# A change to a kernel

A Trainium2 kernel in raw Bass. Each change is traced through the code before it is run; then its result is given, and at the end why.

## The inputs

From the reference program:

~~~python
kernel_name = 'mk_adaln_attn_ffn_d2_seqx_r8_2a09cc'
~~~

The reference program's inputs, by name, type and shape:

~~~text
x: float32 [32, 32, 256]
itok_B_1_198: int32 [32]
itok_B_0_7: int32 [32]
cond_1: float32 [32, 1]
itok_Bx257_0_4111: int32 [32, 257]
itok_B_37_3939: int32 [32]
L0_cond_weights: float32 [200, 32, 32]
L0_attn_ln_g: float32 [256]
L0_attn_ln_b: float32 [256]
L0_attn_Wq: float32 [256, 256]
L0_attn_bq: float32 [256]
L0_attn_Wk: float32 [256, 256]
L0_attn_bk: float32 [256]
L0_attn_Wv: float32 [256, 256]
L0_attn_bv: float32 [256]
L0_attn_Wo: float32 [256, 256]
L0_attn_bo: float32 [256]
L0_cond2_Wg: float32 [256, 1024]
L0_cond2_Wu: float32 [256, 1024]
L0_cond2_Wd: float32 [1024, 256]
L0_cond2_Ag: float32 [8, 256, 16]
L0_cond2_Bg: float32 [8, 16, 1024]
L0_cond2_Au: float32 [8, 256, 16]
L0_cond2_Bu: float32 [8, 16, 1024]
L0_cond2_Ad: float32 [8, 1024, 16]
L0_cond2_Bd: float32 [8, 16, 256]
L0_ffn_w_gate: float32 [1024, 256]
L0_ffn_w_up: float32 [1024, 256]
L0_ffn_w_down: float32 [256, 1024]
L1_cond_Wq: float32 [256, 256]
L1_cond_Wk: float32 [256, 256]
L1_cond_Wv: float32 [256, 256]
L1_cond_Wo: float32 [256, 256]
L1_attn_Wq: float32 [256, 256]
L1_attn_Wk: float32 [256, 256]
L1_attn_Wv: float32 [256, 256]
L1_attn_Wo: float32 [256, 256]
L1_attn_bank_weights: float32 [16, 4]
L1_attn_memories: float32 [4, 16, 16, 16]
L1_attn_memory_norms: float32 [4, 16, 16]
L1_cond2_Wq: float32 [256, 256]
L1_cond2_Wk: float32 [128, 256]
L1_cond2_Wv: float32 [128, 256]
L1_cond2_Wo: float32 [256, 256]
L1_cond2_q_norm_scale: float32 [32]
L1_cond2_k_norm_scale: float32 [32]
L1_cond2_k_blocks: float32 [4112, 4, 16, 32]
L1_cond2_v_blocks: float32 [4112, 4, 16, 32]
L1_ffn_Wr: float32 [16, 256]
L1_ffn_bias: float32 [16]
L1_ffn_Wg: float32 [16, 256, 128]
L1_ffn_Wu: float32 [16, 256, 128]
L1_ffn_Wd: float32 [16, 128, 256]
L1_ffn_sWg: float32 [256, 128]
L1_ffn_sWu: float32 [256, 128]
L1_ffn_sWd: float32 [128, 256]
~~~

## The kernel

This version passes the check below. Parts that the changes do not touch are left out, as marked.

~~~python
import itertools
from contextlib import ExitStack
import numpy as np
import concourse.bass as bass
from concourse import mybir
F32 = mybir.dt.float32
F32R = mybir.dt.float32r
I32 = mybir.dt.int32
U32 = mybir.dt.uint32
ALU = mybir.AluOpType
ACT = mybir.ActivationFunctionType
AXX = mybir.AxisListType.X
# ... lines 13 to 16 left out
NT = T // P
# ... lines 18 to 82 left out
def layout(i):
# ... lines 84 to 87 left out
    f["mix_table"] = i["L0_cond_weights"].reshape(-1, 32)
# ... lines 89 to 161 left out
def program(nc, small_at, x_tok_d, x_feat_d, mix_table, small_d, ints_d, wA_d, wB_d, wF_d, wG_d, wL_d, wP_d,
# ... lines 163 to 167 left out
    with ExitStack() as ctx:
        sems = {}
        def sem(name):
            if name not in sems:
                sems[name] = ctx.enter_context(nc.semaphore(name))
            return sems[name]
# ... lines 174 to 208 left out
        mix_w = cut(work, 12288, 256).rearrange("p (g f) -> p g f", g=NT)
# ... lines 210 to 220 left out
        mix_rows = int_buf(NT)
# ... lines 222 to 262 left out
        class Attention:
# ... lines 264 to 273 left out
            def wait(self, engine, name, count):
                engine.wait_ge(self.s(name), count + (0 if self.biased else ATT_TOTAL[name]))
# ... lines 276 to 561 left out
        class Gated:
# ... lines 563 to 589 left out
            def count(self, name, n):
                for layer in self.earlier:
                    n += (4 if name in ("out", "x_hi", "x_lo") else
                          layer.n_splits if name in ("gu_hi", "gu_lo", "dn_hi", "dn_lo") else
                          0 if name in ("z_done", "z_ready", "z_hi", "z_lo", "zd_ready", "sum_done") else layer.n_units)
                return n
            def wait(self, engine, name, n):
                engine.wait_ge(self.s(name), self.count(name, n))
# ... lines 598 to 1413 left out
        def page_scalar(act):
# ... lines 1415 to 1491 left out
            for b in range(B):
# ... lines 1493 to 1502 left out
                if b == 24:
                    act.wait_ge(sem("route_logit"), 5)
                    nc.scalar.activation(logit[:, PART[0]], ps[:, LOGIT_BANK, D:D + 5 * NE].rearrange("p (g e) -> p g e", e=NE), ACT.Copy)\
# ... lines 1506 to 1527 left out
        def after(n, t=work, top=[r0 + 704]):
# ... lines 1529 to 1531 left out
        PART = (slice(0, 5), slice(5, NT))
        part_len = [s.stop - s.start for s in PART]
        own = after(2 * part_len[0] * NE).rearrange("p (c g e) -> p c g e", c=2, e=NE)
        before = after(P)
# ... lines 1536 to 1541 left out
        rows_of = [rows_both[:, c] for c in range(2)]
# ... lines 1543 to 1595 left out
        def route_half(dve, h):
            tt, ts, stt = nc.vector.tensor_tensor, nc.vector.tensor_scalar, nc.vector.scalar_tensor_tensor
            reduce = nc.vector.tensor_reduce
            g, n_part = PART[h], part_len[h]
# ... lines 1600 to 1729 left out
                yield
            else:
                done(tt(second_delta, ahead[1], known, ALU.subtract))
                settled()
                done(tt(later, later, over_experts(second_delta), ALU.mult))
                settled()
                done(tt(place[:, g], place[:, g], later, ALU.add))
            settled()
            done(tt(own[:, :, 0:n_part], place[:, g].unsqueeze(1).to_broadcast([P, 2, n_part, NE]), pick[:, :, g], ALU.mult))
            yield
            settled()
            done(reduce(placef[:, :, g], own[:, :, 0:n_part], AXX, ALU.add))
            yield
            settled()
            nc.vector.tensor_copy(placei[:, :, g], placef[:, :, g]).then_inc(sem("route_place"), 1)
            state["route_step"] = step[0]
        def first_columns(dve):
            for c in range(2):
                nc.vector.tensor_copy(rows_of[c][:, :, D + 1].bitcast(I32), token_id[:, c * NT:(c + 1) * NT])\
                    .then_inc(sem("route_step1"), 1)
            for c in range(2):
                nc.vector.tensor_tensor(rows_of[c][:, PART[0], D], rst[:, PART[0], c], rst[:, PART[0], 4], ALU.mult)\
                    .then_inc(sem("route_step1"), 1)
        def route_vector(dve):
            for _ in state["first_half"]:
                pass
            for _ in route_half(dve, 1):
                pass
        def over_vector(dve):
            tt, ts = nc.vector.tensor_tensor, nc.vector.tensor_scalar
            step = [state["route_step"]]
            def link(ins):
                ins.then_inc(sem("route_step1"), 1)
                step[0] += 1
                dve.wait_ge(sem("route_step1"), step[0])
            by_tile = lambda a: a.unsqueeze(1).to_broadcast([P, NOVER, NE])
            number = ebase[:, 0:NOVER].unsqueeze(2).to_broadcast([P, NOVER, NE])
            link(tt(tiles[1], tiles[1], tiles[0], ALU.subtract))
            link(nc.vector.scalar_tensor_tensor(ahead[1], ahead[1], upto[0][:, NE - 1:NE], ahead[0], ALU.add, ALU.subtract))
            link(nc.vector.scalar_tensor_tensor(upto[1], tiles[1], float(P), ahead[1], ALU.mult, ALU.add))
            yield
            link(tt(over_oh, by_tile(ahead[0]), number, ALU.is_le))
            yield
            for edge, sign in ((upto[0], ALU.subtract), (ahead[1], ALU.add), (upto[1], ALU.subtract)):
                link(tt(over_b, by_tile(edge), number, ALU.is_le))
                link(tt(over_oh, over_oh, over_b, sign))
                yield
            link(tt(over_t, over_oh, by_tile(const("e16")), ALU.mult))
            yield
            link(nc.vector.tensor_reduce(jw, over_t, AXX, ALU.add))
            link(ts(jw, jw, float(P), const("slot_at"), ALU.mult, ALU.add))
            nc.vector.tensor_copy(over_w, jw).then_inc(sem("route_place"), 1)
        PIECES = (slice(0, 1), slice(1, 6), slice(6, NE), slice(NE, N_TILE))
        def tile_x(t):
            return x_tile[:, t, :]
        def tile_w(t):
            return w_low[:, t, :] if t < LOW else w_high[:, t - LOW, :] if t < NE else w_over[t - NE]
        def experts_tensor(pe):
            def turn(t):
                pe.wait_ge(sem(f"x_read{sum(t >= piece.start for piece in PIECES) - 1}"), 16)
                if t >= 2:
                    pe.wait_ge(sem("tile_x"), t - 1)
                for k in range(KC):
                    tr = nc.tensor.transpose(ps[:, 6 + t % 2, k * P:(k + 1) * P], tile_x(t)[:, k * P:(k + 1) * P], ident)
                tr.then_inc(sem("tile_turned"), 1)
            def gate_up(t):
                pe.wait_ge(sem("tile_x"), t + 1)
                if t >= NE:
                    pe.wait_ge(sem(f"w_over{(t - NE) % 3}"), 16 * ((t - NE) // 3 + 1))
                if t >= 2:
                    pe.wait_ge(sem("tile_h"), t - 1)
                for m in range(2):
                    for k in range(KC):
                        mm = nc.tensor.matmul(ps[:, t % 2, m * P:(m + 1) * P], tile_w(t)[:, (2 * m + k) * P:(2 * m + k + 1) * P],
                                              x_turned[:, t % 2, k * P:(k + 1) * P], start=(k == 0), stop=(k == KC - 1))
                mm.then_inc(sem("tile_gu"), 1)
            def down(t):
                pe.wait_ge(sem("tile_h"), t + 1)
                if t >= 2:
                    pe.wait_ge(sem("tile_y"), t - 1)
# ... lines 1810 to 1820 stand in the diff
                    down(t - 2)
            for q in range(4):
                pe.wait_ge(sem("chosen_sum"), q + 1)
                for k in range(KC):
                    for g in (2 * q, 2 * q + 1):
                        tr = nc.tensor.transpose(ps[:, 2 * q + k, (g % 2) * P:(g % 2 + 1) * P], chosen[:, g, 0, k * P:(k + 1) * P],
                                                 ident)
                tr.then_inc(sem("chosen_turned"), 1)
        def experts_vector(dve):
            def keep_x(t):
                dve.wait_ge(sem("tile_turned"), t + 1)
                if t >= 2:
                    dve.wait_ge(sem("tile_gu"), t - 1)
                nc.vector.tensor_copy(x_turned[:, t % 2, :], ps[:, 6 + t % 2, 0:D]).then_inc(sem("tile_x"), 1)
            def hidden(t):
                dve.wait_ge(sem("tile_act"), t + 1)
                if t >= 2:
                    dve.wait_ge(sem("tile_down"), t - 1)
                nc.vector.tensor_tensor(unit_h[:, t % 2, :], ps[:, t % 2, P:2 * P], unit[:, t % 2, :], ALU.mult)\
                    .then_inc(sem("tile_h"), 1)
            for t in range(N_TILE + 1):
                if t < N_TILE:
                    keep_x(t)
                if t >= 1:
                    hidden(t - 1)
            for q in range(5):
                if q < 4:
                    g = slice(2 * q, 2 * q + 2)
                    dve.wait_ge(sem(f"chosen{q}"), 16)
                    nc.vector.tensor_tensor(chosen[:, g, 0], chosen[:, g, 0], chosen[:, g, 1], ALU.add).then_inc(sem("chosen_sum"), 1)
                if q >= 1:
                    h = q - 1
                    dve.wait_ge(sem("chosen_turned"), h + 1)
                    to = xT[:, :, h * D:(h + 1) * D]
                    nc.vector.tensor_tensor(to, ps[:, 2 * h:2 * h + 2, 0:D], to, ALU.add).then_inc(sem("ffn_out"), 1)
        def experts_scalar(act):
            for t in range(N_TILE + 1):
                if t < N_TILE:
                    act.wait_ge(sem("tile_gu"), t + 1)
                    if t >= 2:
                        act.wait_ge(sem("tile_h"), t - 1)
                    nc.scalar.activation(unit[:, t % 2, :], ps[:, t % 2, 0:P], ACT.Silu).then_inc(sem("tile_act"), 1)
                if t >= 1:
# ... lines 1864 to 1870 stand in the diff
                        .then_inc(sem("tile_y"), 1)
        def send_half(pool, h):
            if h == 0:
# ... lines 1874 to 1886 stand in the diff
            for t in range(N_TILE):
                pool.wait_ge(sem("tile_y"), t + 1)
                send(chosen_d, by(tile_x(t)[:, D + 1:ROW]), y_tile[:, t % 8, :], None, bounds_check=2 * T - 1, oob_is_err=False)\
                    .then_inc(sem(f"y_sent{t // 4 % 2}"), 16)
        def route_exponents(act, h):
            g = PART[h]
            act.wait_ge(sem(f"route_step{h}"), ROUTE_SHIFTED[h])
            nc.scalar.activation(prb[:, g], prb[:, g], ACT.Exp).then_inc(sem("route_exp"), 1)
            nc.scalar.activation(rst[:, g, 0:2], rst[:, g, 0:2], ACT.Exp).then_inc(sem("route_exp"), 1)
        def keep_rows(act, b):
            act.wait_ge(sem("rows_made"), b + 1)
            for c in range(2):
                nc.scalar.activation(rows_of[c][:, 2 * b:2 * b + 2, 0:D],
                                     ps[:, ROW_BANK[b], :].rearrange("p (g f) -> p g f", g=2), ACT.Copy)\
                    .then_inc(sem("rows_kept"), 1)
        def route_scalar(act):
            keep_rows(act, 1)
            route_exponents(act, 1)
            keep_rows(act, 2)
            keep_rows(act, 3)
        att_a = Attention(xnT, 0, ("mix_out", 0), ("ld_wA", 16), True, xT)
        att_b = Attention(xT, 2048, ("ffn_out", 4), ("ld_late", 48), False, None)
        att_b.first_wait = fold_query
        att_b.beside_tensor = lambda pe, c: lin_query(pe, 0, c)
        att_b.beside_vector = lin_first_vector
        att_b.beside_scalar = lin_first_scalar
        def weights(base, *shapes):
            got = []
            for k, n in shapes:
                got.append(cut(wbig, base, k * n).rearrange("p (k n) -> p k n", k=k))
                base += k * n
            return got
        ag, au, wguA, wdA, bd = weights(0, (KC, P), (KC, P), (2 * KC + 2, HID), (HID // P, D + P), (1, D))
        wguB, wdB = weights(wF_d.shape[1], (2 * KC, HID), (HID // P, D))
        shared = w_high[:, NE - LOW, :]
        wguE, wdE = [shared[:, a:a + n * w].rearrange("p (k n) -> p k n", k=n) for a, n, w in ((0, 2 * KC, P), (2 * D, 1, D))]
        lora = {"first": [ag, au], "down_second": bd[:, 0, :]}
        state = {}
        def prep_vector(first):
            def run(dve, i):
                if "prep" not in state:
                    state["prep"] = prep_run(dve)
                state["prep"](PREP[first + i])
            return run
        def prep_tensor(pe, i):
            if i != SPREAD_UNIT:
                return
            pe.wait_ge(sem("prep_step"), N_SPREAD)
            nc.tensor.transpose(ps[:, 3, 0:B], krow[:, 0:P], ident[0:B, 0:B])
            nc.tensor.matmul(ps[:, 3, B:NGT], last32.rearrange("p q j -> p (q j)"), row("seqdiv"), start=True, stop=True)
            nc.tensor.matmul(ps[:, 3, 64:64 + 3 * B * NWR], row("ones"), spread.rearrange("p k b s -> p (k b s)"),
                             start=True, stop=True).then_inc(sem("prep_spread"), 1)
        def angles_scalar(act, i):
            if i != 15:
                return
            act.wait_ge(sem("prep_step"), N_PREP)
            nc.scalar.activation(sinb.rearrange("p g f -> p (g f)"), ang[:, :], ACT.Sin).then_inc(sem("rope_ready"), 1)
            nc.scalar.activation(cosb.rearrange("p g f -> p (g f)"), angc[:, :], ACT.Sin).then_inc(sem("rope_ready"), 1)
            lin_coef_scalar(act)
        def gather(dst, table, rows, bound=None):
            return nc.gpsimd.indirect_dma_start(
                dst, None, table, bass.IndirectOffsetOnAxis(ap=rows.bitcast(U32), axis=0),
                **({} if bound is None else {"bounds_check": bound, "oob_is_err": False}))
        def cached_rows(pool, i):
            if i == 0:
                pool.wait_ge(sem("ffn_z_done"), 4)
                pool.wait_ge(sem("prep_step"), N_SPREAD + 3)
            for t in range(i * B // UNITS, (i + 1) * B // UNITS):
                gather(kv[:, t, :], cache, key_rowi[:, t:t + 1]).then_inc(sem("cached"), 16)
        ffn_a = Gated([], xT, wguA, wdA, HID // P, ("att_out", 0), "ld_wF", ("att_pv_done", NT), ("att_pv_done", NT),
                      lora=lora, out_to=yT, extra_tensor=prep_tensor, extra_vector=prep_vector(0))
        ffn_b = Gated([ffn_a], yT, wguB, wdB, HID // P, ("ffn_out", 0), "ld_wG", ("ffn_up_done", 15), ("ffn_down_done", 15),
                      add=True, out_to=xT, extra_vector=prep_vector(UNITS), extra_scalar=angles_scalar, extra_gpsimd=cached_rows)
        ffn_a.following, ffn_b.early = ffn_b, 1
        moe = Gated([ffn_a, ffn_b], None, None, wdE, 1, None, "ld_wE", None, None)
        SHARED_BANK, SUM_BANK = ((7, LOGIT_BANK), (3, 2)), ((0, 1), (4, 5))
        def shared_tensor(pe):
            gu = shared_gu.rearrange("p (k m j) -> p k m j", k=KC, m=2)
            def gate_up(n):
                for m in range(2):
                    if SHARED_BANK[n][m] == LOGIT_BANK:
                        pe.wait_ge(sem("route_step1"), ROUTE_BIASED[1])
                    if SHARED_BANK[n][m] == 2:
                        pe.wait_ge(sem("route_place"), 2)
                    for k in range(KC):
                        mm = nc.tensor.matmul(ps[:, SHARED_BANK[n][m], :], gu[:, k, m, :], oT[:, k, n * HALF:(n + 1) * HALF],
                                              start=(k == 0), stop=(k == KC - 1))
                    mm.then_inc(sem("ffn_gate_done" if m == 0 else "ffn_up_done"), 1)
            def down(n):
                moe.wait(pe, "h_ready", n + 1)
                for oc in range(KC):
# ... lines 1978 to 1987 stand in the diff
            next(over)
            next(over)
            for n in range(2):
                moe.wait(dve, "up_done", n + 1)
                moe.wait(dve, "act_ready", n + 1)
                nc.vector.tensor_tensor(hid[:, n, :], ps[:, SHARED_BANK[n][1], :], gated[:, n, :], ALU.mult)\
                    .then_inc(sem("ffn_h_ready"), 1)
                next(over)
                next(over)
            for n in range(2):
                moe.wait(dve, "down_done", n + 1)
                for oc in range(KC):
                    to = xT[:, oc, n * HALF:(n + 1) * HALF]
                    nc.vector.tensor_tensor(to, ps[:, SUM_BANK[n][oc], :], to, ALU.add).then_inc(sem("ffn_out"), 1)
            for _ in over:
                pass
        def shared_scalar(act):
            for n in range(2):
                moe.wait(act, "gate_done", n + 1)
                nc.scalar.activation(gated[:, n, :], ps[:, SHARED_BANK[n][0], :], ACT.Silu).then_inc(sem("ffn_act_ready"), 1)
        block = ctx.enter_context(nc.Block())
        @block.sync
        def _(sp):
            sp.dma_start(ints[:, :], ints_d).then_inc(sem("ld_ints"), 16)
# ... lines 2012 to 2018 stand in the diff
            sp.dma_start(xT.rearrange("p c t -> p (c t)"), x_feat_d).then_inc(sem("ld_x_feat"), 16)
            n = wF_d.shape[1]
            pieces = 3
            cuts = [n * i // pieces for i in range(pieces + 1)]
            for i in range(pieces):
                sp.wait_ge(sem("att_scores_done"), i + 1)
                sp.dma_start(wbig[:, cuts[i]:cuts[i + 1]], wF_d[:, cuts[i]:cuts[i + 1]]).then_inc(sem("ld_wF"), 16)
            sp.wait_ge(sem("att_scores_done"), 4)
            sp.dma_start(wbig[:, n:n + wG_d.shape[1]], wG_d).then_inc(sem("ld_wG"), 16)
            sp.dma_start(wmid[:, 2048:4096], wB_d).then_inc(sem("ld_late"), 16)
            sp.dma_start(wmid[:, 4096:4096 + wL_d.shape[1]], wL_d).then_inc(sem("ld_late"), 16)
            sp.dma_start(wrt[:, :], wR_d).then_inc(sem("ld_late"), 16)
            sp.wait_ge(sem("att_out"), ATT_TOTAL["out"])
            sp.dma_start(sorted_d.rearrange("(t p) f -> p t f", p=P),
                         blank.unsqueeze(1).to_broadcast([P, N_TILE, ROW])).then_inc(sem("sorted_blank"), 16)
            sp.wait_ge(sem("ffn_out"), 8)
            sp.dma_start(wpage, wP_d).then_inc(sem("ld_wP"), 16)
            sp.dma_start(shared_gu, wE_d[NE * P:(NE + 1) * P, 0:2 * D]).then_inc(sem("ld_wP"), 16)
            for n in range(2):
                sp.wait_ge(sem("page_rot"), n + 1)
                sp.wait_ge(sem("page_v_raw"), n + 1)
                sp.dma_start(new_kv[n * HALF:(n + 1) * HALF, :].rearrange("(g p) f -> p g f", p=P),
                             newkv[:, 4 * n:4 * n + 4, :]).then_inc(sem("page_new"), 16)
            sp.wait_ge(sem("lin_scaled"), 16)
            sp.wait_ge(sem("lin_mem"), 4)
            sp.wait_ge(sem("overlay2"), 16 * 10)
            sp.wait_ge(sem("overlay3"), 16 * 10)
# ... lines 2046 to 2052 stand in the diff
            sp.wait_ge(sem("route_place"), 3)
            sp.wait_ge(sem("ffn_out"), moe.count("out", 4))
            for j in range(NOVER):
                if j >= 3:
                    sp.wait_ge(sem(f"w_over{j % 3}"), 16 * (j // 3))
                row = nc.sync.value_load(over_w[0:1, j:j + 1], min_val=0, max_val=NE * P)
                sp.dma_start(w_over[j], wE_d[bass.ds(row, P), :]).then_inc(sem(f"w_over{j % 3}"), 16)
            sp.wait_ge(sem("y_sent0"), 16 * 16)
            sp.wait_ge(sem("y_sent1"), 16 * 15)
            for q in range(4):
                sp.dma_start(chosen[:, 2 * q:2 * q + 2].rearrange("p g c f -> p g (c f)"),
                             chosen_d.rearrange("(g p c) f -> p g (c f)", c=2, p=P)[:, 2 * q:2 * q + 2])\
                    .then_inc(sem(f"chosen{q}"), 16)
            for q in range(4):
                sp.wait_ge(sem("ffn_out"), moe.count("out", 4 + q + 1))
                sp.dma_start(out.rearrange("(c p) t -> p c t", p=P)[:, :, q * D:(q + 1) * D],
                             xT[:, :, q * D:(q + 1) * D]).then_inc(sem("stored"), 16)
            sp.wait_ge(sem("stored"), 64)
        @block.gpsimd
# ... lines 2072 to 2078 stand in the diff
            pool.wait_ge(sem("ffn_down_done"), ffn_b.count("down_done", 16))
            nc.gpsimd.memset(vpar.rearrange("p g a h d -> p (g a h d)"), 0.0).then_inc(sem("zeroed"), 1)
            nc.gpsimd.memset(pdiag.rearrange("p r h q -> p (r h q)"), 0.0).then_inc(sem("zeroed"), 1)
            pool.wait_ge(sem("cached"), 16 * B)
            att_b.gpsimd(pool)
            pool.wait_ge(sem("att_pv_done"), 2 * NT)
            nc.gpsimd.tensor_tensor(token_low, const("token").unsqueeze(1).to_broadcast([P, 3, P]),
                                    const("quad")[:, 0:3].unsqueeze(2).to_broadcast([P, 3, P]), ALU.mult)\
                .then_inc(sem("page_token"), 1)
            nc.gpsimd.tensor_tensor(token_high, const("token"), const("quad")[:, 3:4].to_broadcast([P, P]), ALU.mult)\
                .then_inc(sem("page_token"), 1)
            pool.wait_ge(sem("prep_step"), N_PREP)
            order = [t for q4 in range(B // 4) for t in [B + q4] + list(range(4 * q4, 4 * q4 + 4))]
            pool.wait_ge(sem("page_new"), 32)
            pool.wait_ge(sem("page_rot"), 2)
            for n, t in enumerate(order):
                q4 = n // 5
                if q4 >= 4 and n % 5 == 0:
                    pool.wait_ge(sem(f"overlay{q4 % 4}"), 16 * 5)
                gather(kv[:, t, :], new_kv, new_rowi[:, t:t + 1], T - 1).then_inc(sem(f"overlay{q4 % 4}"), 16)
            send_half(pool, 0)
            send_half(pool, 1)
            experts_gpsimd(pool)
        @block.scalar
        def _(act):
            act.wait_ge(sem("masks"), 1)
            z = zeros.unsqueeze(1).to_broadcast([P, 8, 512])
            nc.scalar.activation(vpar.rearrange("p g a h d -> p g (a h d)"), z, ACT.Copy).then_inc(sem("zeroed"), 1)
            nc.scalar.activation(pdiag.rearrange("p r h q -> p (r h q)").rearrange("p (k x) -> p k x", k=8), z, ACT.Copy)\
                .then_inc(sem("zeroed"), 1)
            for h in range(2):
                act.wait_ge(sem("mix_var"), h + 1)
                nc.scalar.activation(rstd[:, 4 * h:4 * h + 4], rstd[:, 4 * h:4 * h + 4], ACT.Sqrt)\
                    .then_inc(sem("mix_sqrt"), 1)
            att_a.scalar(act)
            ffn_a.scalar(act)
            ffn_b.scalar(act)
            act.wait_ge(sem("ffn_down_done"), ffn_b.count("down_done", 16))
            att_b.scalar(act)
            lin_scalar(act)
            page_scalar(act)
            route_scalar(act)
            shared_scalar(act)
            experts_scalar(act)
        @block.vector
        def _(dve):
            nc.vector.memset(zeros, 0.0).then_inc(sem("masks"), 1)
            dve.wait_ge(sem("ld_ints"), 16)
            nc.vector.scalar_tensor_tensor(mix_rows, ints[:, 0:NT], 32.0, ints[:, ints_d.shape[1] - NT:ints_d.shape[1]],
                                           ALU.mult, ALU.add).then_inc(sem("mix_rows"), 1)
            dve.wait_ge(sem("ld_early"), 16)
            nc.vector.tensor_scalar(admask[:, :], ints[:, 2 * NT:2 * NT + B], const("adapter"), None, ALU.is_equal)\
                .then_inc(sem("masks"), 1)
            nc.vector.memset(blank[:, 0:D + 1], 0.0).then_inc(sem("masks"), 1)
            nc.vector.tensor_copy(blank[:, D + 1:ROW].bitcast(I32), no_token).then_inc(sem("masks"), 1)
            nc.vector.tensor_scalar(temps[:, :], const("temp"), 4.0, 0.25, ALU.min, ALU.mult).then_inc(sem("masks"), 1)
            def mix_moments(pair):
                dve.wait_ge(sem("mixed"), 2 * pair + 2)
                for g in (2 * pair, 2 * pair + 1):
                    nc.vector.bn_stats(stats[:, g, :], ps[:, pair, (g % 2) * D:(g % 2 + 1) * D]).then_inc(sem("mix_moments"), 1)
                for g in (2 * pair, 2 * pair + 1):
                    dve.wait_ge(sem("mix_moments"), 4 * pair + g % 2 + 1)
                    nc.vector.bn_aggr(meanvar[:, g, :], stats[:, g, :]).then_inc(sem("mix_moments"), 1)
            def mix_normalize(h):
                q = slice(4 * h, 4 * h + 4)
                dve.wait_ge(sem("mix_moments"), 8 * h + 8)
                nc.vector.tensor_scalar(rstd[:, q], meanvar[:, q, 1], 1e-5, None, ALU.add).then_inc(sem("mix_var"), 1)
                dve.wait_ge(sem("mix_sqrt"), h + 1)
                nc.vector.reciprocal(rstd[:, q], rstd[:, q]).then_inc(sem("mix_rstd"), 1)
                dve.wait_ge(sem("mix_rstd"), h + 1)
                for g in range(4 * h, 4 * h + 4):
                    nc.vector.tensor_scalar(xn_tok[:, g, :], ps[:, g // 2, (g % 2) * D:(g % 2 + 1) * D],
                                            meanvar[:, g, 0:1], rstd[:, g:g + 1], ALU.subtract, ALU.mult)\
                        .then_inc(sem("mix_norm"), 1)
            def mix_affine(h):
                for c in range(KC):
                    dve.wait_ge(sem("mix_turned"), 2 * h + c + 1)
                    nc.vector.tensor_scalar(xnT[:, c, h * HALF:(h + 1) * HALF], ps[:, 4 + 2 * c + h, :],
                                            const("ln_g")[:, c:c + 1], const("ln_b")[:, c:c + 1], ALU.mult, ALU.add)\
                        .then_inc(sem("mix_out"), 1)
            mix_moments(0)
            mix_moments(1)
            mix_normalize(0)
            mix_moments(2)
            mix_affine(0)
            mix_moments(3)
            mix_normalize(1)
            mix_affine(1)
            att_a.vector(dve)
            dve.wait_ge(sem("masks"), 5)
            ffn_a.vector(dve)
            ffn_b.vector(dve)
            lin_coef(dve)
            keep_fold(dve)
            att_b.vector(dve)
            lin_vector(dve)
            page_vector(dve)
            route_vector(dve)
            shared_vector(dve)
            experts_vector(dve)
        @block.tensor
# ... lines 2180 to 2186 stand in the diff
                                          start=True, stop=True)
                mm.then_inc(sem("mixed"), 1)
            def mix_turn(h):
                for c in range(KC):
                    for g in range(4 * h, 4 * h + 4):
                        pe.wait_ge(sem("mix_norm"), g + 1)
                        tr = nc.tensor.transpose(ps[:, 4 + 2 * c + h, (g % 4) * P:(g % 4 + 1) * P],
                                                 xn_tok[:, g, c * P:(c + 1) * P], ident)
                    tr.then_inc(sem("mix_turned"), 1)
            for g in range(6):
                mix(g)
            pe.wait_ge(sem("ld_early"), 16)
            mix_turn(0)
            mix(6)
            mix(7)
            att_a.second_input = lambda: mix_turn(1)
            att_a.tensor(pe)
            ffn_a.tensor(pe)
            ffn_b.tensor(pe)
            att_b.tensor(pe)
            lin_tensor(pe)
            page_tensor(pe)
            route_tensor(pe)
            shared_tensor(pe)
            experts_tensor(pe)
def kernel(**inputs):
    import concourse.bacc as _bacc
    from concourse.bass_utils import run_bass_kernel_spmd as _run
    nc = _bacc.Bacc("TRN2", target_bir_lowering=False, num_devices=1)
    arrays, args = {}, []
    packed, small_at = layout({k: np.asarray(v) for k, v in inputs.items()})
    for name in ("x_tok", "x_feat", "mix_table", "small", "ints", "wA", "wB", "wF", "wG", "wL", "wP", "cache", "wR", "wE"):
        a = np.ascontiguousarray(packed[name])
        arrays[f"in_{name}_dram"] = a
        args.append(nc.dram_tensor(f"in_{name}_dram", a.shape, mybir.dt.from_np(a.dtype), kind="ExternalInput").ap())
    args.append(nc.dram_tensor("out_0_dram", (D, T), F32, kind="ExternalOutput").ap())
    program(nc, small_at, *args)
    r = _run(nc, [arrays], core_ids=[0])
    return r.results[0]["out_0_dram"].T.reshape(B, S, D)
~~~

## The check

Each version is built for the chip and then run in the instruction-level simulator with its race detector on. The run must end, and the outputs must be finite and agree with the reference within bounds. A version can fail by a data race, a semaphore race, a deadlock, NaN or inf, wrong values, a read of memory that it has not written, or a refusal by the build. The simulator fills memory that was never written with NaN and refuses most reads of bytes that still belong to an earlier tile.

## Change 1, to the kernel above

~~~diff
--- before.py
+++ after.py
@@ -1810,11 +1810,12 @@
                 nc.tensor.matmul(ps[:, 4 + t % 2, 0:D], unit_h[:, t % 2, :], tile_w(t)[:, 2 * D:3 * D], start=True, stop=True)\
                     .then_inc(sem("tile_down"), 1)
             pe.wait_ge(sem("ffn_h_ready"), moe.count("h_ready", 2))
-            pe.wait_ge(sem("ffn_out"), moe.count("out", 4))
-            pe.wait_ge(sem("ld_wE_low"), 16)
             for t in range(N_TILE + 2):
                 if t < N_TILE:
                     turn(t)
+                if t == 1:
+                    pe.wait_ge(sem("ffn_out"), moe.count("out", 4))
+                    pe.wait_ge(sem("ld_wE_low"), 16)
                 if 1 <= t <= N_TILE:
                     gate_up(t - 1)
                 if t >= 2:
@@ -1864,7 +1865,9 @@
                     u = t - 1
                     act.wait_ge(sem("tile_down"), u + 1)
                     if u == 0:
-                        act.wait_ge(sem("sent"), 16 * 2 * NT)
+                        act.wait_ge(sem("rows_moved0"), 32 + 16 * 8)
+                        act.wait_ge(sem("rows_moved1"), 32 + 16 * 4)
+                        act.wait_ge(sem("rows_moved2"), 32 + 16 * 4)
                     if u >= 8 and u % 4 == 0:
                         act.wait_ge(sem(f"y_sent{u // 4 % 2}"), 64 * (u // 8))
                     nc.scalar.activation(y_tile[:, u % 8, :], ps[:, 4 + u % 2, 0:D], ACT.Copy, scale=tile_x(u)[:, D:D + 1])\
@@ -1874,13 +1877,15 @@
                 pool.wait_ge(sem("sorted_blank"), 16)
                 pool.wait_ge(sem("route_step1"), 4)
             pool.wait_ge(sem("route_place"), h + 1)
+            n = 2 * PART[h].start
             for b in range(PART[h].start // 2, (PART[h].stop + 1) // 2):
                 for c in range(2):
                     pool.wait_ge(sem("rows_kept"), 2 * b + c + 1)
                     for g in range(max(2 * b, PART[h].start), min(2 * b + 2, PART[h].stop)):
                         nc.gpsimd.indirect_dma_start(
                             sorted_d, bass.IndirectOffsetOnAxis(ap=placei[:, c, g:g + 1].bitcast(U32), axis=0),
-                            rows_of[c][:, g, :], None).then_inc(sem("sent"), 16)
+                            rows_of[c][:, g, :], None).then_inc(sem(f"rows_moved{(n >= 8) + (n >= 12)}"), 16)
+                        n += 1
         def experts_gpsimd(pool):
             send = nc.gpsimd.indirect_dma_start
             by = lambda rows: bass.IndirectOffsetOnAxis(ap=rows.bitcast(U32), axis=0)
@@ -1978,10 +1983,13 @@
                     mm = nc.tensor.matmul(ps[:, SUM_BANK[n][oc], :], wdE[:, 0, oc * P:(oc + 1) * P], hid[:, n, :], start=True, stop=True)
                 mm.then_inc(sem("ffn_down_done"), 1)
             gate_up(0)
+            pe.wait_ge(sem("rows_moved0"), 32 + 16 * 8)
             gate_up(1)
             pe.wait_ge(sem("rows_kept"), 8)
             pe.wait_ge(sem("ld_wE"), 16)
+            pe.wait_ge(sem("rows_moved1"), 32 + 16 * 4)
             down(0)
+            pe.wait_ge(sem("rows_moved2"), 32 + 16 * 4)
             down(1)
         def shared_vector(dve):
             over = over_vector(dve)
@@ -2012,7 +2020,7 @@
             sp.dma_start(x_tok.rearrange("p g f -> p (g f)"), x_tok_d).then_inc(sem("ld_x_tok"), 16)
             sp.dma_start(small[:, 0:n_early], small_d[:, 0:n_early]).then_inc(sem("ld_early"), 16)
             for pair in range(NT // 2):
-                sp.wait_ge(sem(f"mix_gather{pair}"), 32)
+                sp.wait_ge(sem(f"rows_moved{pair}"), 32)
                 if pair == 1:
                     sp.dma_start(wmid[:, 0:2048], wA_d).then_inc(sem("ld_wA"), 16)
             sp.dma_start(small[:, n_early:], small_d[:, n_early:]).then_inc(sem("ld_small"), 16)
@@ -2046,7 +2054,9 @@
             by_expert = wE_d.rearrange("(e p) f -> p e f", p=P)
             sp.dma_start(w_high, by_expert[:, LOW:NE + 1, :]).then_inc(sem("ld_wE"), 16)
             sp.dma_start(w_low, by_expert[:, 0:LOW, :]).then_inc(sem("ld_wE_low"), 16)
-            sp.wait_ge(sem("sent"), 16 * 2 * NT)
+            sp.wait_ge(sem("rows_moved0"), 32 + 16 * 8)
+            sp.wait_ge(sem("rows_moved1"), 32 + 16 * 4)
+            sp.wait_ge(sem("rows_moved2"), 32 + 16 * 4)
             sp.wait_ge(sem("page_pv"), B // 4)
             for n, t in enumerate(PIECES):
                 sp.dma_start(x_tile[:, t, :], sorted_d.rearrange("(t p) f -> p t f", p=P)[:, t, :]).then_inc(sem(f"x_read{n}"), 16)
@@ -2072,7 +2082,7 @@
         def _(pool):
             pool.wait_ge(sem("mix_rows"), 1)
             for g in range(NT):
-                gather(mix_w[:, g, :], mix_table, mix_rows[:, g:g + 1]).then_inc(sem(f"mix_gather{g // 2}"), 16)
+                gather(mix_w[:, g, :], mix_table, mix_rows[:, g:g + 1]).then_inc(sem(f"rows_moved{g // 2}"), 16)
             att_a.gpsimd(pool)
             ffn_a.gpsimd(pool)
             ffn_b.gpsimd(pool)
@@ -2180,7 +2190,7 @@
         def _(pe):
             pe.wait_ge(sem("ld_x_tok"), 16)
             def mix(g):
-                pe.wait_ge(sem(f"mix_gather{g // 2}"), 32)
+                pe.wait_ge(sem(f"rows_moved{g // 2}"), 32)
                 for j in range(4):
                     q = slice(32 * j, 32 * j + 32)
                     mm = nc.tensor.matmul(ps[q, g // 2, (g % 2) * D:(g % 2 + 1) * D], mix_w[q, g, :], x_tok[q, g, :],
~~~

### Trace

1. The diff, in order.
 - `experts_tensor`: the waits on `ffn_out` and `ld_wE_low` move from before the loop to t == 1, after `turn(1)` and before `gate_up(0)`. This concerns PSUM banks 6, 7 and 0, plus `x_tile`, `x_turned` and `w_low`.
 - `experts_scalar`: the wait on `sent` becomes waits on `rows_moved0` (160), `rows_moved1` (96) and `rows_moved2` (96).
 - `send_half`: a counter `n` selects the semaphore of each indirect send.
 - `shared_tensor`: waits on `rows_moved0`, `rows_moved1` and `rows_moved2` are added around `gate_up(1)`, `down(0)` and `down(1)`.
 - sync: its pair loop uses `rows_moved{pair}`, and the `sent` wait is replaced by three waits.
 - gpsimd and `mix`: `mix_gather{g // 2}` becomes `rows_moved{g // 2}`.

2. Counter in `send_half`. `PART = (slice(0, 5), slice(5, NT))`. NT is 8, as `for q in range(4)` with `g = slice(2 * q, 2 * q + 2)` and `mix(6)`, `mix(7)` agree. For h=0, n starts at 0 and b runs over 0, 1, 2.
 - b=0 sends g 0, 1 for both c, so n is 0..3.
 - b=1 sends g 2, 3, so n is 4..7.
 - b=2 has `range(4, min(6, 5))`, that is g=4 for both c, so n is 8, 9.

 For h=1, n starts at 10 and b runs over 2, 3.
 - b=2 has `range(max(4, 5), 6)`, g=5, so n is 10, 11.
 - b=3 sends g 6, 7, so n is 12..15.

 The sum `(n >= 8) + (n >= 12)` formats as 0, 1 or 2. The counts are eight, four and four sends.

3. Totals. Each of `rows_moved0`, `rows_moved1` and `rows_moved2` first receives two gathers, 32. The final values are 32+128=160, 32+64=96 and 96. `rows_moved3` stays at 32. Every new wait asks for exactly the final total, so no subset of increments can meet it. The Trainium skill's DMA page warns that DMAs in flight on one semaphore make intermediate values meaningless; only complete sums are awaited here.

4. Can a send's increment satisfy a wait for 32 meant for the gathers? On sync, `rows_moved{pair}` is waited on for all four pairs before the `sorted_blank` DMA is issued, and the first send follows `pool.wait_ge(sem("sorted_blank"), 16)`. On tensor, `mix(0)` to `mix(7)` wait before attention, and the sends need `rows_kept`, which comes after `rows_made` from later tensor work. Both waiters have therefore passed 32 before any send is issued. The gathers' increments have also landed by then, since sync saw 32 on each. The reuse is ordered.

5. Does a new wait on tensor close a cycle? `rows_moved0` at 160 needs n=0..7, all in half 0: `route_place` 1, `route_step1` 4, `rows_kept` up to 4.
 - `route_place` 1 comes from the first half of routing, which is exhausted before `shared_vector`.
 - `rows_kept` 4 comes from `keep_rows(act, 1)`, first in `route_scalar`, fed by `rows_made` from `route_tensor`, earlier on tensor.

 The gpsimd queue reaches the sends after the overlay gathers, which depend on page work and not on the shared expert's tensor work. `rows_moved1` also needs `route_place` 2 and `rows_kept` 6; `rows_moved2` needs `rows_kept` 8. These come from `route_vector` and `route_scalar`, both ahead of the shared stage on their queues. `gate_up(1)` already waits for `route_place` 2 before bank 2. None of these producers needs `gate_up(1)`, `down(0)` or `down(1)`. No cycle.

6. Do the tensor waits starve the others? `shared_vector` waits for `up_done` 2 and `down_done`, which arrive later but do arrive. Sync issues `w_high` before its own `rows_moved` waits, so `ld_wE` is not held by them.

7. Moved waits: first trips. t=0 runs `turn(0)` into bank 6. t=1 runs `turn(1)` into bank 7, then both waits, then `gate_up(0)`. t=2 runs `turn(2)`, `gate_up(1)`, `down(0)`. The last trip, t=N_TILE+1, only runs `down(N_TILE - 1)`. The two turns now run without `ffn_out`.

8. Is anyone still on banks 6 and 7? `SHARED_BANK` is `((7, LOGIT_BANK), (3, 2))`; `SUM_BANK` is `((0, 1), (4, 5))`. The adds that `ffn_out` counts read 0, 1, 4 and 5 only. Bank 7 is read by the scalar Silu of n=0, and the logit bank by the vector multiply. The kept wait `moe.count("h_ready", 2)` follows both multiplies, each of which waited for `act_ready`, so those reads are complete. The number of `LOGIT_BANK` is left out, but if it is 6 its reader is that same multiply, and the earlier logit read precedes `ROUTE_BIASED[1]`. Row banks are covered by `rows_kept` 8. The PSUM collision rule in the Trainium skill is per bank and quadrant, and no other engine is left on these two.

9. Bank 0 and the weights: `gate_up(0)` writes `ps[:, 0]`, read by the shared add, and reads `w_low`. Both waits stand before it. `gate_up(1)` on bank 1 and `down` on banks 4 and 5 come later still.

10. Does `keep_x(0)` now write `x_turned` too early? It waits for `tile_turned` and sits after `shared_vector` on the vector queue, which has waited for `down_done` 2; tensor's reads of `oT`, `hid` and `shared_gu` are finished. What the `ld_wE_low` wait implied about others (`lin_scaled`, `lin_mem`, overlays) is still implied by `x_read0`, since sync passed those waits before issuing `x_read0`. The last shared add touches `xT` and sum banks, not bank 6 or `x_turned`. `hidden(0)` depends on `gate_up(0)`, after the waits.

11. Reads of `x_tile`: `turn` keeps `x_read` waits. Sync issues `x_read0` to `x_read3` after all three sends' totals and before its own `ffn_out` wait, so early turns cannot block it. All 16 sends are complete before `sorted_d` is read.

12. `y_tile` reuse: scalar waits for 160, 96 and 96 before u=0, the same 16 sends as 16 * 2 * NT counted. Printed lines retain no use of `sent` or `mix_gather`; left-out lines cannot be judged.

13. Weighing: the riskiest new access is `turn(1)` writing bank 7 before `ffn_out`, closed by the `ffn_h_ready` wait. Next is semaphore reuse, closed by `sorted_blank`. Counts match and no cycle appears. The forecast is that the version runs to the end with correct values.

Verdict before the run: it passes the check (chance of passing: 92 in 100).

### Result

The version passed the check.

## Why change 1 passed

A near version failed with a semaphore race:

~~~text
SemaphoreRace: PE (I-6641) waits for semaphore $127 sent >= 128, which can be met by Pool (I-849) (incremented it to 16), Pool (I-852) (incremented it to 32), Pool (I-856) (incremented it to 48), Pool (I-859) (incremented it to 64), Pool (I-863) (incremented it to 80), Pool (I-866) (incremented it to 96), Pool (I-870) (incremented it to 112), Pool (I-873) (incremented it to 128) and also by Pool (I-856) (incremented it to 48), Pool (I-859) (incremented it to 64), Pool (I-863) (incremented it to 80), Pool (I-866) (incremented it to 96), Pool (I-870) (incremented it to 112), Pool (I-873) (incremented it to 128), Pool (I-877) (incremented it to 144), Pool (I-881) (incremented it to 160): on har [cut]
~~~

From that version to this one (the hunks that bear on the fault; 2 others are left out):

~~~diff
--- before.py
+++ after.py
@@ -1876,4 +1878,5 @@
                 pool.wait_ge(sem("route_step1"), 4)
             pool.wait_ge(sem("route_place"), h + 1)
+            n = 2 * PART[h].start
             for b in range(PART[h].start // 2, (PART[h].stop + 1) // 2):
                 for c in range(2):
@@ -1882,5 +1885,6 @@
                         nc.gpsimd.indirect_dma_start(
                             sorted_d, bass.IndirectOffsetOnAxis(ap=placei[:, c, g:g + 1].bitcast(U32), axis=0),
-                            rows_of[c][:, g, :], None).then_inc(sem("sent"), 16)
+                            rows_of[c][:, g, :], None).then_inc(sem(f"rows_moved{(n >= 8) + (n >= 12)}"), 16)
+                        n += 1
         def experts_gpsimd(pool):
             send = nc.gpsimd.indirect_dma_start
@@ -1980,11 +1984,11 @@
                 mm.then_inc(sem("ffn_down_done"), 1)
             gate_up(0)
-            pe.wait_ge(sem("sent"), 16 * 8)
+            pe.wait_ge(sem("rows_moved0"), 32 + 16 * 8)
             gate_up(1)
             pe.wait_ge(sem("rows_kept"), 8)
             pe.wait_ge(sem("ld_wE"), 16)
-            pe.wait_ge(sem("sent"), 16 * 12)
+            pe.wait_ge(sem("rows_moved1"), 32 + 16 * 4)
             down(0)
-            pe.wait_ge(sem("sent"), 16 * 15)
+            pe.wait_ge(sem("rows_moved2"), 32 + 16 * 4)
             down(1)
         def shared_vector(dve):
@@ -2017,5 +2021,5 @@
             sp.dma_start(small[:, 0:n_early], small_d[:, 0:n_early]).then_inc(sem("ld_early"), 16)
             for pair in range(NT // 2):
-                sp.wait_ge(sem(f"mix_gather{pair}"), 32)
+                sp.wait_ge(sem(f"rows_moved{pair}"), 32)
                 if pair == 1:
                     sp.dma_start(wmid[:, 0:2048], wA_d).then_inc(sem("ld_wA"), 16)
@@ -2077,5 +2083,5 @@
             pool.wait_ge(sem("mix_rows"), 1)
             for g in range(NT):
-                gather(mix_w[:, g, :], mix_table, mix_rows[:, g:g + 1]).then_inc(sem(f"mix_gather{g // 2}"), 16)
+                gather(mix_w[:, g, :], mix_table, mix_rows[:, g:g + 1]).then_inc(sem(f"rows_moved{g // 2}"), 16)
             att_a.gpsimd(pool)
             ffn_a.gpsimd(pool)
@@ -2185,5 +2191,5 @@
             pe.wait_ge(sem("ld_x_tok"), 16)
             def mix(g):
-                pe.wait_ge(sem(f"mix_gather{g // 2}"), 32)
+                pe.wait_ge(sem(f"rows_moved{g // 2}"), 32)
                 for j in range(4):
                     q = slice(32 * j, 32 * j + 32)
~~~

The fragile place is the set of tensor waits that count sends partway. The near version had `pe.wait_ge(sem("sent"), 16 * 8)` while all 16 sends incremented `sent`. The message lists two sets of eight increments that reach 128: Pool I-849 to I-873, and I-856 to I-881, which leaves out I-849 and I-852. So 128 does not say which sends landed. The Trainium skill's DMA page states the same rule: when DMAs in flight share a semaphore, a later one's completions can fill the count.

Now `sem(f"rows_moved{(n >= 8) + (n >= 12)}")` with `n = 2 * PART[h].start` gives eight, four and four sends. The waits ask for 160, 96 and 96, each the semaphore's final total, including 32 from two mix gathers. No subset reaches it.

Reusing the gather semaphores is the second risk. The sync loop passes `rows_moved{pair}` at 32 for every pair before it issues the blank DMA, and the first send waits for `sorted_blank`. The `mix` waits are also behind, since sends need `rows_kept`, fed by later tensor work. The near waits for 192 and 240 were also partial; the message does not name them.

The trace in hindsight. The forecast was right. Steps 2 and 3 decided it: the counter gives eight, four and four sends, and 160, 96 and 96 are final totals, which is what the near version's wait for 128 lacked. Step 4 closed the reuse of the gather semaphores. Step 8 rested on the left-out number of `LOGIT_BANK`, and step 5 on left-out `route_tensor` and page code; the pass settles both for the simulator only. A chip run is not run.

To carry over. When waits are added partway through a series of DMAs from one queue, check that each awaits the full total of its own semaphore, or that every increment it does not count is ordered after the wait or after the increments it counts. If that semaphore served earlier DMAs, check that the new increments are ordered after every earlier wait, or after the increments that this wait counted.
